# A change to a kernel

A Trainium2 kernel in raw Bass. Each change is traced through the code before it is run; then its result is given, and at the end why.

## The inputs

From the reference program:

~~~python
kernel_name = 'mk_prb_d1_jaxref_r4_c44b06'
~~~

The reference program's inputs, by name, type and shape:

~~~text
L0_attn_x: float32 [2, 2048, 256]
L0_attn_W_Q: float32 [16, 64, 256]
L0_attn_b_Q: float32 [16, 64]
L0_attn_W_K: float32 [16, 64, 256]
L0_attn_b_K: float32 [16, 64]
L0_attn_W_V: float32 [16, 64, 256]
L0_attn_b_V: float32 [16, 64]
L0_attn_W_O: float32 [16, 256, 64]
L0_attn_b_O: float32 [256]
L0_ffn_router_weight: float32 [32, 256]
L0_ffn_e_score_correction_bias: float32 [32]
L0_ffn_gate_up_proj: float32 [32, 256, 256]
L0_ffn_down_proj: float32 [32, 256, 128]
L0_ffn_shared_gate: float32 [512, 256]
L0_ffn_shared_up: float32 [512, 256]
L0_ffn_shared_down: float32 [256, 512]
~~~

## The kernel

This version passes the check below. Parts that the changes do not touch are left out, as marked.

~~~python
from contextlib import ExitStack
import concourse.bass as bass
from concourse import mybir
F32 = mybir.dt.float32
F32R = mybir.dt.float32r
BF16 = mybir.dt.bfloat16
U32 = mybir.dt.uint32
ALU = mybir.AluOpType
ACT = mybir.ActivationFunctionType
AX = mybir.AxisListType
P = 128
B, T, D = 2, 2048, 256
TOK = B * T
NT = TOK // P
DK = D // P
H, DH = 16, 64
E, K = 32, 8
I, SI = 128, 512
CAP = 512
LIMIT, SCALE, EPS = 7.0, 2.5, 1e-5
CH = 512
NC = TOK // CH
TPC = CH // P
NS = T // P
SLOTS = E * CAP
def wait_pos(eng, sem, value):
    if not isinstance(value, int) or value > 0:
        eng.wait_ge(sem, value)
def wait_apart(eng, sem, value, passed):
    if isinstance(value, int):
        wait_pos(eng, sem, value)
    else:
        eng.wait_ge(sem, value)
        eng.sem_inc(passed, 1)
class Memory:
    def __init__(self, nc, stack, tag):
        self.nc, self.stack, self.tag = nc, stack, tag
    def sb(self, name, shape, dt=F32):
        return self.stack.enter_context(self.nc.sbuf_tensor(f"{self.tag}_{name}", shape, dt))
    def ps(self, name, shape, dt=F32):
        return self.stack.enter_context(self.nc.psum_tensor(f"{self.tag}_{name}", shape, dt))
    def sem(self, name):
        return self.stack.enter_context(self.nc.semaphore(f"{self.tag}_{name}"))
    def sems(self, name, n):
        return [self.sem(f"{name}{i}") for i in range(n)]
def project_and_route(nc, io, scr, keep, ahead):
    with ExitStack() as stack:
# ... lines 48 to 51 left out
        xnT = m.sb("xnT", [P, DK, TOK])
        wq = m.sb("wq", [P, DK, H * DH])
        wk = m.sb("wk", [P, DK, H * DH])
        wv = m.sb("wv", [P, DK, H * DH])
        wg = m.sb("wg", [P, DK, SI])
        wu = m.sb("wu", [P, DK, SI])
# ... lines 58 to 60 left out
        bk = m.sb("bk", [P, H // 2])
        bv = m.sb("bv", [P, H * DH])
        bo = m.sb("bo", [P, D])
        eb = m.sb("eb", [P, E])
# ... lines 65 to 133 left out
        XG = NT // 4
        ZR = SLOTS // P // 4
        N_WEIGHTS = 11
        ROUTED = 3
        ZEROS_FIRST = 10
        COUNTS_AT = 7
        EXPERTS_AT = 24
        def qk_units(c):
            for u in range(H):
                yield c * H + u, u, u % 2, u // 2
        @block.sync
        def _(sp):
# ... lines 146 to 159 left out
            def zero_rows(g):
                sp.dma_start(scr["xbuf"].rearrange("(g p r) d -> g p (r d)", p=P, r=4)[g], zeros
                             ).then_inc(zero_stored, 16)
# ... lines 163 to 165 left out
            def store_qk(c):
                for n, u, is_key, pair in qk_units(c):
                    dst = scr["k"].rearrange("(x a) t -> a x t", a=2) if is_key else scr["q"]
                    wait_apart(sp, qk_lo, n + 1, sp_waits)
                    for part, src in ((0, part_hi), (1, part_lo)):
                        sp.dma_start(dst[part, pair * P:(pair + 1) * P, bass.ds(c * CH, CH)],
                                     src[:, u % 4, :].bitcast(F32)).then_inc(qk_stored[u % 4], 16)
                    if isinstance(n, int) and n % 2 and ZEROS_FIRST + n // 2 < ZR:
                        zero_rows(ZEROS_FIRST + n // 2)
            for c in range(ROUTED):
# ... lines 176 to 181 left out
            for t in range(NT):
                if t == EXPERTS_AT:
                    for q in range(2):
                        sp.wait_ge(scattered[q], NT // 2 * K * 16)
                    for e in range(2):
                        load_expert(sp, io, scr, ahead, e, e)
                for half in range(2):
                    n = 2 * t + half
                    wait_apart(sp, v_summed, n + 1, sp_waits)
                    sp.dma_start(scr["v"][half * 8:half * 8 + 8, :, t, :].rearrange("h p c -> p h c"),
                                 v_rows[:, n % 4, :].rearrange("p (h c) -> p h c", c=DH)
                                 ).then_inc(v_stored[n % 4], 16)
            for n in range(4):
# ... lines 195 to 249 left out
        @block.scalar
        def _(act):
            def sigmoid(c):
                act.wait_ge(logits_done, c + 1)
                wait_pos(act, scores_turned, c - 1)
                nc.scalar.activation(score_T[:, c % 2, :], ps[0:E, 6 + c % 2, :], ACT.Sigmoid
                                     ).then_inc(sigmoid_done, 1)
            for c in range(NC):
                for n in (2 * c, 2 * c + 1):
                    act.wait_ge(xt_ready, n + 1)
                    nc.scalar.copy(xnT[:, n % 2, c * CH:(c + 1) * CH], ps[:, n % 4, :]).then_inc(xnT_done, 1)
                if c:
                    sigmoid(c - 1)
            sigmoid(NC - 1)
            for half in range(2):
                act.wait_ge(scores_turned, (half + 1) * NC // 2)
                nc.scalar.copy(score[:, half * 16:half * 16 + 16, :],
                               ps[:, 4 + half, :].rearrange("p (t e) -> p t e", e=E)).then_inc(score_done, 1)
            def qk_high(c):
                for n, u, is_key, pair in qk_units(c):
                    bias = (bk if is_key else bq)[:, pair:pair + 1]
                    act.wait_ge(qk_ready, n + 1)
                    wait_pos(act, qk_stored[u % 4], (c * 4 + u // 4) * 32)
                    nc.scalar.activation(part_hi[:, u % 4, :], ps[:, 4 + u % 4, :], ACT.Identity, bias=bias
                                         ).then_inc(qk_hi, 1)
                    if isinstance(c, int):
                        wait_pos(act, qk_lo, n - 1)
                        nc.scalar.activation(qk_sums[:, u % 2, :], ps[:, 4 + u % 4, :], ACT.Identity, bias=bias
                                             ).then_inc(qk_sum, 1)
            for c in range(ROUTED):
                qk_high(c)
            with act.Fori(0, NC) as c:
                for u in range(4):
                    act.wait_ge(gu_ready, c * 4 + u + 1)
                    nc.scalar.activation(silu_g[:, u % 2, :], ps[:, 2 * (u % 2), :], ACT.Silu
                                         ).then_inc(silu_done, 1)
            with act.Fori(ROUTED, NC) as c:
                qk_high(c)
        @block.vector
        def _(dve):
            nc.vector.memset(zeros, 0.0).then_inc(zero_made, 1)
            for g in range(4):
# ... lines 292 to 302 left out
                for t in tiles:
                    last = nc.vector.tensor_scalar(xn[:, t, :], x_sb[:, t, :], moments[:, t, 0:1],
                                                   rstd[:, t:t + 1], ALU.subtract, ALU.mult)
                    if t % TPC == TPC - 1:
                        last.then_inc(xn_done, 1)
            steps = [0]
            def link(ins):
                steps[0] += 1
                ins.then_inc(route_step, 1)
                dve.wait_ge(route_step, steps[0])
# ... lines 313 to 319 left out
            for t in range(NT):
                last = nc.vector.max(top[:, t, :], key[:, t, :])
            link(last)
            for t in range(NT):
# ... lines 324 to 327 left out
            link(nc.vector.tensor_tensor(mask[:, :, :], ta[:, :, :], key[:, :, :], ALU.not_equal))
            link(nc.vector.tensor_tensor(weight[:, :, :], score[:, :, :], mask[:, :, :], ALU.mult))
            link(nc.vector.tensor_reduce(wsum[:, :], weight[:, :, :], AX.X, ALU.add))
            link(nc.vector.tensor_scalar(wsum[:, :], wsum[:, :], 1e-20, None, ALU.add))
            link(nc.vector.reciprocal(wsum[:, :], wsum[:, :]))
            link(nc.vector.tensor_tensor(weight[:, :, :], weight[:, :, :],
                                         wsum[:, :].unsqueeze(2).to_broadcast([P, NT, E]), ALU.mult))
            nc.vector.tensor_scalar(weight[:, :, :], weight[:, :, :], SCALE, None, ALU.mult)
            dve.wait_ge(counts_done, 1)
            counts = ps[:, 2:4, :].rearrange("p b (t e) -> p (b t) e", e=E)
# ... lines 338 to 347 left out
            link(nc.vector.scalar_tensor_tensor(out=b[:, :, :], in0=a[:, :, :], scalar=float(CAP),
                                                in1=mask[:, :, :], op0=ALU.is_lt, op1=ALU.mult))
            dve.wait_ge(consts_made, 1)
            link(nc.vector.tensor_tensor(a[:, :, :], a[:, :, :], ebase[:, :, :], ALU.add))
            link(nc.vector.tensor_tensor(key[:, :, :], a[:, :, :], b[:, :, :], ALU.mult))
            for t in range(NT):
                last = nc.vector.max(top[:, t, :], key[:, t, :])
            link(last)
            rows = ta[:, 0:K, :].rearrange("p k e -> p (k e)")
            flat = top[:, :, :].rearrange("p t k -> p (t k)")
            link(nc.vector.tensor_scalar(rows, flat, 0.0, spare[:, :], ALU.is_equal, ALU.mult))
            nc.vector.scalar_tensor_tensor(out=keep["index"][:, :, :].rearrange("p t k -> p (t k)"), in0=rows,
                                           scalar=-1.0, in1=flat, op0=ALU.add, op1=ALU.add
                                           ).then_inc(index_done, 1)
            dve.wait_ge(index_done, 1)
            for k in range(K):
                link(nc.vector.tensor_tensor(ta[:, :, :], key[:, :, :],
                                             top[:, :, k:k + 1].to_broadcast([P, NT, E]), ALU.is_equal))
                link(nc.vector.tensor_tensor(tb[:, :, :], ta[:, :, :], weight[:, :, :], ALU.mult))
                nc.vector.tensor_reduce(keep["gain"][:, :, k:k + 1], tb[:, :, :], AX.X, ALU.add)
            def shared(c):
                for u in range(4):
# ... lines 370 to 372 left out
                    nc.vector.tensor_tensor(hid[:, u, :], silu_g[:, u % 2, :], ps[:, 2 * (u % 2) + 1, :],
                                            ALU.mult).then_inc(hid_done, 1)
                dve.wait_ge(down_ready, c + 1)
                wait_pos(dve, base_stored, c * 16)
# ... lines 377 to 385 left out
            with dve.Fori(ROUTED, NC) as c:
                for n, u, is_key, pair in qk_units(c):
                    bias = (bk if is_key else bq)[:, pair:pair + 1]
                    dve.wait_ge(qk_hi, n + 1)
                    nc.vector.scalar_tensor_tensor(out=part_lo[:, u % 4, :], in0=ps[:, 4 + u % 4, :], scalar=bias,
                                                   in1=part_hi[:, u % 4, :].bitcast(F32), op0=ALU.add,
                                                   op1=ALU.subtract).then_inc(qk_lo, 1)
# ... lines 393 to 400 left out
        def _(pe):
            def logits(c):
                pe.wait_ge(xnT_done, 2 * c + 2)
                wait_pos(pe, sigmoid_done, c - 1)
                for k in range(DK):
                    last = nc.tensor.matmul(ps[0:E, 6 + c % 2, :], wr[:, k, :], xnT[:, k, c * CH:(c + 1) * CH],
                                            start=(k == 0), stop=(k == DK - 1))
                last.then_inc(logits_done, 1)
            def turn_scores(c):
                pe.wait_ge(sigmoid_done, c + 1)
                for t in range(c * TPC, (c + 1) * TPC):
                    last = nc.tensor.transpose(ps[:, 4 + t // 16, (t % 16) * E:(t % 16 + 1) * E],
                                               score_T[:, c % 2, t % TPC * P:(t % TPC + 1) * P],
                                               keep["ident"][0:E, 0:E])
                last.then_inc(scores_turned, 1)
# ... lines 416 to 434 left out
            def counts():
                pe.wait_ge(mask_done, 1)
                for h in range(2):
                    nc.tensor.matmul(ps[:, h, :], earlier[:, :], maskb[:, h * 512:(h + 1) * 512],
                                     start=True, stop=True)
                    last = nc.tensor.matmul(ps[:, 2 + h, :], onesb[:, :], maskb[:, h * 512:(h + 1) * 512],
                                            start=True, stop=True)
                last.then_inc(counts_done, 1)
            pe.wait_ge(weights_loaded, N_WEIGHTS * 16)
            pe.wait_ge(score_done, 2)
            def qk(c):
                for n, u, is_key, pair in qk_units(c):
                    w = wk if is_key else wq
                    wait_pos(pe, qk_lo, n - 3)
                    for k in range(DK):
                        last = nc.tensor.matmul(ps[:, 4 + u % 4, :], w[:, k, pair * P:(pair + 1) * P],
                                                xnT[:, k, bass.ds(c * CH, CH)],
                                                start=(k == 0), stop=(k == DK - 1))
                    last.then_inc(qk_ready, 1)
                    if isinstance(c, int) and n == COUNTS_AT:
                        counts()
            def gate_up(c, u):
                wait_pos(pe, hid_done, c * 4 + u - 1)
                for bank, w in ((2 * (u % 2), wg), (2 * (u % 2) + 1, wu)):
                    for k in range(DK):
                        last = nc.tensor.matmul(ps[:, bank, :], w[:, k, u * P:(u + 1) * P],
                                                xnT[:, k, bass.ds(c * CH, CH)],
                                                start=(k == 0), stop=(k == DK - 1))
                last.then_inc(gu_ready, 1)
# ... lines 464 to 488 left out
            for n in range(2 * NT):
                t, half = n // 2, n % 2
                wait_pos(pe, v_summed, n - 3)
                for k in range(DK):
                    last = nc.tensor.matmul(ps[:, n % 4, :], xnT[:, k, t * P:(t + 1) * P],
                                            wv[:, k, half * 512:(half + 1) * 512],
                                            start=(k == 0), stop=(k == DK - 1))
                last.then_inc(v_ready, 1)
def load_expert(sp, io, scr, ahead, e, q):
    sp.dma_start(ahead["xe"][:, q, :, :], scr["xbuf"][bass.ds(e * CAP, CAP), :]
                 .rearrange("(t p) d -> p t d", p=P)).then_inc(ahead["loaded"][q], 16)
    sp.dma_start(ahead["gu"][:, q, :, :], io["gu"][bass.ds(e, 1), :, :, :]
                 .rearrange("a p k o -> p (a k) o")).then_inc(ahead["loaded"][q], 16)
    sp.dma_start(ahead["dn"][:, q, :], io["dn"][bass.ds(e, 1), :, :]
                 .rearrange("a p d -> p (a d)")).then_inc(ahead["loaded"][q], 16)
def run_experts(nc, io, scr, keep, ahead, start):
    with ExitStack() as stack:
        m = Memory(nc, stack, "ex")
        ps = m.ps("ps", [P, 8, CH])
        CT = CAP // P
# ... lines 509 to 531 left out
            def load(i):
                for q in range(2):
                    e = 2 * i + q
                    wait_apart(sp, turned, 2 * i + q - 1, sp_waits)
                    wait_apart(sp, gu_ready, 2 * i + q - 1, sp_waits)
                    wait_apart(sp, dn_kept, 2 * i + q - 1, sp_waits)
                    load_expert(sp, io, scr, ahead, e, q)
# ... lines 539 to 544 left out
        def _(pool):
            def store(i):
                for q in range(2):
                    e = 2 * i + q
                    wait_apart(pool, ye_done, 2 * i + q + 1, pool_waits)
                    pool.dma_start(scr["ye"][bass.ds(e * CAP, CAP), :].rearrange("(t p) d -> p t d", p=P),
                                   ye[:, q, :, :]).then_inc(stored[q], 16)
            with pool.Fori(0, E // 2) as i:
                store(i)
        @block.scalar
        def _(act):
            def turn(i, q):
                n = 2 * i + q
                act.wait_ge(turned, n + 1)
                nc.scalar.copy(xeT[:, q, :, :], ps[:, 0:2, :]).then_inc(xeT_done, 1)
            def down(i, q):
                n = 2 * i + q
                act.wait_ge(down_ready, n + 1)
                wait_pos(act, stored[q], i * 16)
                nc.scalar.copy(ye[:, q, :, :].rearrange("p t d -> p (t d)"),
                               ps[:, 2:4, :].rearrange("p b c -> p (b c)")).then_inc(ye_done, 1)
            def silu(i, q):
                n = 2 * i + q
                act.wait_ge(gate_done, n + 1)
                nc.scalar.activation(silu_g[:, q, :], gate[:, q, :], ACT.Silu).then_inc(silu_done, 1)
            for q in range(2):
                turn(0, q)
                silu(0, q)
            def both(i):
                for q in range(2):
                    turn(i, q)
                    down(i - 1, q)
                    silu(i, q)
            both(1)
            with act.Fori(2, E // 2) as i:
                both(i)
            for q in range(2):
                down(E // 2 - 1, q)
        @block.vector
        def _(dve):
            def hidden(i):
                for q in range(2):
# ... lines 587 to 590 left out
                    nc.vector.tensor_scalar(gate[:, q, :], ps[:, 4 + 2 * q, :], LIMIT, None, ALU.min
                                            ).then_inc(gate_done, 1)
                    nc.vector.tensor_scalar(up[:, q, :], ps[:, 5 + 2 * q, :], LIMIT, -LIMIT, ALU.min, ALU.max
                                            ).then_inc(up_done, 1)
                    dve.wait_ge(up_done, n + 1)
                    dve.wait_ge(silu_done, n + 1)
                    nc.vector.tensor_tensor(hid[:, q, :], silu_g[:, q, :], up[:, q, :], ALU.mult
                                            ).then_inc(hid_done, 1)
            hidden(0)
            with dve.Fori(1, E // 2) as i:
                hidden(i)
        @block.tensor
        def _(pe):
            def turn(i, q):
                pe.wait_ge(loaded[q], i * 48 + 48)
                wait_pos(pe, xeT_done, 2 * i + q)
                for k in range(DK):
                    for t in range(CT):
                        last = nc.tensor.transpose(ps[:, k, t * P:(t + 1) * P],
                                                   xe[:, q, t, k * P:(k + 1) * P], keep["ident"][:, :])
                last.then_inc(turned, 1)
            def gate_up(i, q):
                n = 2 * i + q
                pe.wait_ge(xeT_done, n + 1)
                wait_pos(pe, up_done, n - 1)
                for side in range(2):
                    for k in range(DK):
                        last = nc.tensor.matmul(ps[:, 4 + 2 * q + side, :], gu[:, q, k, side * I:(side + 1) * I],
                                                xeT[:, q, k, :], start=(k == 0), stop=(k == DK - 1))
                last.then_inc(gu_ready, 1)
            def down(i, q):
                n = 2 * i + q
                pe.wait_ge(hid_done, n + 1)
                pe.wait_ge(dn_kept, n + 1)
                wait_pos(pe, ye_done, n)
                for t in range(CT):
                    last = nc.tensor.matmul(ps[:, 2 + t // 2, (t % 2) * D:(t % 2 + 1) * D],
                                            hid[:, q, t * P:(t + 1) * P], dn_old[:, q, :], start=True, stop=True)
                last.then_inc(down_ready, 1)
            for q in range(2):
                turn(0, q)
                gate_up(0, q)
            def both(i):
                for q in range(2):
                    turn(i, q)
                    down(i - 1, q)
                    gate_up(i, q)
            both(1)
            with pe.Fori(2, E // 2) as i:
                both(i)
            for q in range(2):
                down(E // 2 - 1, q)
GT = 4
TILES = T // P
GROUPS = TILES // GT
QD = P // 32
MOVED = 14
TURNED = NS - MOVED
PV_LAG = 2 * GT + 1
OUT_LAG = 3 * GT + 2
LAST = OUT_LAG + TILES
PV_PLACES = ((12, 16), (0, 4), (4, 8), (8, 12))
FETCHED = {2: (0, 2), 6: (2, 5), 10: (5, 8)}
SCALED = {6: (0, 2), 10: (2, 5), 14: (5, 8)}
ADDED = {8: (0, 2), 12: (2, 5), 15: (5, 8)}
RING = 4
FIRST_TILES = (14, 15, 13, 12)
ACROSS = (0, 2, 1, 3)
EARLY = ((0, 2), (4, 6))
LATE = (2, 4)
PV_BANK, TURN_BANK = 6, 7
def load_q(sp, scr, start, b, h, g):
    for part, dst in ((0, start["q_hh"]), (1, start["q_ll"])):
        src = scr["q"][part, bass.ds(h * DH, DH), b * T + g * CH:b * T + (g + 1) * CH]
        sp.dma_start(dst[:, g % 2, :].bitcast(F32), src.unsqueeze(1).to_broadcast([DH, 2, CH])
                     ).then_inc(start["q_loaded"][g % 2], 16)
def load_k(sp, scr, start, b, h, side, part):
    keys = slice(part * T // 2, (part + 1) * T // 2)
    sp.dma_start(start["k_hl"][:, side, keys].bitcast(F32),
                 scr["k"][bass.ds(h * P, P), b * T + part * T // 2:b * T + (part + 1) * T // 2]
                 ).then_inc(start["k_loaded"][side], 16)
def attend(nc, io, scr, keep, ahead, start):
    with ExitStack() as stack:
        m = Memory(nc, stack, "at")
        ps = m.ps("ps", [P, 8, CH])
        q_hh, q_ll, k_hl, q_loaded, k_loaded = (start[name] for name in ("q_hh", "q_ll", "k_hl",
                                                                         "q_loaded", "k_loaded"))
        v = m.sb("v", [P, NS, DH])
        wo = ahead["dn"]
        oT = ahead["xe"][:, 0, :, :].rearrange("p t d -> p (t d)").rearrange("p (g c) -> p g c", c=CH)
        prob = m.sb("prob", [P, 2, T])
        blocks = m.sb("blocks", [P, 2, QD, GT, MOVED, 32])
        moved = m.sb("moved", [P, 2, QD, GT, MOVED, 32])
        turned_sb = m.sb("turned_sb", [P, 2, TURNED, QD, GT, 32])
        acc = start["acc"]
        half_max = m.sb("half_max", [P, 2, 2])
        neg_max = m.sb("neg_max", [P, 2])
        half_sum = m.sb("half_sum", [P, TILES, 2])
        total = m.sb("total", [P, TILES])
        inv = m.sb("inv", [P, TILES])
        g_index = m.sb("g_index", [P, K], U32)
        g_gain = m.sb("g_gain", [P, K])
        rows_first = ahead["gu"][:, :, :, :].rearrange("p q k o -> p (q k) o")
        rows_last = ahead["xe"][:, 1, :, :]
        scaled_sb = m.sb("scaled", [P, RING, D])
        v_loaded = m.sems("v_loaded", GT)
        wo_loaded = m.sems("wo_loaded", 2)
        early_scored = m.sem("early_scored")
        late_scored = m.sem("late_scored")
        max_step = m.sem("max_step")
        max_done = m.sem("max_done")
        early_exp = m.sem("early_exp")
        late_exp = m.sem("late_exp")
        blocks_done = m.sem("blocks_done")
        exchanged = m.sems("exchanged", 2)
        diag_done = m.sem("diag_done")
        turned = m.sem("turned")
        copied = m.sem("copied")
        pv_done = m.sem("pv_done")
        oT_done = m.sem("oT_done")
        sum_step = m.sem("sum_step")
        inv_done = m.sem("inv_done")
        projected = m.sem("projected")
        scaled = m.sem("scaled")
        added = m.sem("added")
        base_loaded = m.sems("base_loaded", 4)
        first_stored = m.sems("first_stored", 4)
        out_stored = m.sem("out_stored")
        g_staged = m.sem("g_staged")
        gathered = m.sems("gathered", 3)
        g_scaled = m.sem("g_scaled")
        g_added = m.sem("g_added")
        sp_waits, pool_waits, act_waits = m.sem("sp_waits"), m.sem("pool_waits"), m.sem("act_waits")
        block = stack.enter_context(nc.Block())
        def slots(b, h):
            single = isinstance(h, tuple) and len(h) == 1
            i, u = (0, 0) if single else h if isinstance(h, tuple) else (0, h)
            h = h[0] if single else 2 * i + u
            head = b * H + h
            pair, side = b * (H // 2) + i + u // 2, u % 2
            opens = b == 0 and isinstance(h, int) and h == 0
            for s in range(LAST if b == B - 1 and isinstance(h, int) and h == H - 1 else TILES):
                tile = head * TILES + s
                back = [(s - 1) // GT, (s - PV_LAG) // GT, (s - OUT_LAG) // GT]
                turn = not opens or s >= 1
                pv = not opens or s >= PV_LAG
                out = not opens or s >= OUT_LAG
                yield dict(
                    s=s, h=h, head=head, tile=tile, scores=s < TILES, side=side, pair=pair,
                    out_side=1 - side if s < OUT_LAG else side, out_pair=pair - 1 if s < OUT_LAG and not side else pair,
                    diag=(head * GROUPS + (s - 5) // GT, (s - 5) // GT % 2, (s - 5) % GT)
                    if (not opens or s >= 5) and s < TILES + 5 and (s - 5) % GT < 2 else None,
                    turn=(head * GROUPS + back[0], back[0] % 2, (s - 1) % GT) if turn and s <= TILES else None,
                    late=(not opens or s >= 2) and s <= TILES + 1,
                    pv=(head * GROUPS + back[1], back[1] % GROUPS, (s - PV_LAG) % GT)
                    if pv and s < PV_LAG + TILES else None,
                    out=(head * GROUPS + back[2], back[2] % GROUPS, (s - OUT_LAG) % GT, s < OUT_LAG)
                    if out and s < OUT_LAG + TILES else None)
        def over_heads(eng, body):
            for b in range(B):
                for s in slots(b, 0):
                    body(b, 0, s)
                with nc.Fori(0, H // 2 - 1, engines=[eng.engine], hint_back_edge=True) as i:
                    for u in (1, 2):
                        for s in slots(b, (i, u)):
                            body(b, (i, u), s)
                for s in slots(b, H - 1):
                    body(b, H - 1, s)
        def over_single_heads(eng, body):
            for b in range(B):
                for s in slots(b, 0):
                    body(b, 0, s)
                with nc.Fori(1, H - 1, engines=[eng.engine], hint_back_edge=True) as h:
                    for s in slots(b, (h,)):
                        body(b, (h,), s)
                for s in slots(b, H - 1):
                    body(b, H - 1, s)
        def exchanges(head, g):
            return (head * (GROUPS // 2) + g // 2 + 1) * (QD * (QD - 1) * 16)
        @block.sync
        def _(sp):
            def next_q(b, h, g):
                group = (b * H + h) * GROUPS + g
                wait_apart(sp, late_scored, GT * (group - 1), sp_waits)
                load_q(sp, scr, start, b, h, g)
            def next_k(b, h, side, part):
                wait_apart(sp, late_scored, (b * H + h - 1) * TILES, sp_waits)
                load_k(sp, scr, start, b, h, side, part)
            def load_v(b, h, place):
                wait_apart(sp, pv_done, GT * ((b * H + h) * GROUPS - 1) + place + 1, sp_waits)
                first, end = PV_PLACES[place]
                sp.dma_start(v[:, first:end, :],
                             scr["v"][bass.ds(h, 1), :, b * NS + first:b * NS + end, :]
                             .rearrange("a p t c -> p (a t) c")).then_inc(v_loaded[place], 16)
            def load_wo(b, h, side):
                wait_apart(sp, projected, (b * H + h - 1) * TILES + 1, sp_waits)
                sp.dma_start(wo[:, side, :], io["wo"][bass.ds(h, 1), :, :].rearrange("a p d -> p (a d)")
                             ).then_inc(wo_loaded[side], 16)
            def exchange(b, h, g):
                group = (b * H + h) * GROUPS + g
                wait_apart(sp, pv_done, GT * (group - 1), sp_waits)
                wait_apart(sp, blocks_done, GT * (group + 1), sp_waits)
                for turn in range(1, QD):
                    for r, c in zip(ACROSS, ACROSS[turn:] + ACROSS[:turn]):
                        sp.dma_start(moved[c * 32:(c + 1) * 32, g % 2, r, :, :, :],
                                     blocks[r * 32:(r + 1) * 32, g % 2, c, :, :, :]
                                     ).then_inc(exchanged[g % 2], 16)
            def load_base(b, q):
                tiles = slice(q * GT, (q + 1) * GT)
                if b:
                    sp.wait_ge(first_stored[q], 16)
                elif q == GROUPS // 2:
                    for side in range(2):
                        sp.wait_ge(start["ye_stored"][side], E // 2 * 16)
                sp.dma_start(acc[:, tiles, :], scr["base"][:, b * TILES + q * GT:b * TILES + (q + 1) * GT, :]
                             ).then_inc(base_loaded[q], 16)
            def store_first(q):
                sp.wait_ge(added, (H - 1) * TILES + (q + 1) * GT)
                sp.dma_start(io["out"][q * GT * P:(q + 1) * GT * P, :].rearrange("(t p) d -> p t d", p=P),
                             acc[:, q * GT:(q + 1) * GT, :]).then_inc(first_stored[q], 16)
            def renew(b, h, step):
                if not isinstance(h, int) or h > 0:
                    return
                if b == 0:
                    load_base(0, step)
                if b == 1:
                    store_first(step)
                    if step:
                        load_base(1, step - 1)
                    if step == GROUPS - 1:
                        load_base(1, step)
            def store_out(b):
                for t in range(TILES):
                    sp.wait_ge(added, ((b + 1) * H - 1) * TILES + t + 1)
                    sp.dma_start(io["out"][(b * TILES + t) * P:(b * TILES + t + 1) * P, :], acc[:, t, :]
                                 ).then_inc(out_stored, 16)
            def head_loads(b, h, side, before, following):
# ... lines 828 to 835 left out
                load_wo(b, h, side)
                for place in range(1, GT):
                    load_v(b, h, place)
                next_q(b, h, 3)
                if following is not None:
# ... lines 841 to 848 left out
            for b in range(B):
                head_loads(b, 0, 0, (b - 1, H - 1) if b else None, (b, 1))
                with sp.Fori(0, H // 2 - 1) as i:
                    for u in (1, 2):
                        head_loads(b, 2 * i + u, u % 2, (b, 2 * i + u - 1), (b, 2 * i + u + 1))
                head_loads(b, H - 1, 1, (b, H - 2), (b + 1, 0) if b + 1 < B else None)
            exchange(B - 1, H - 1, GROUPS - 1)
            store_out(B - 1)
# ... lines 857 to 859 left out
        def row(k):
            return rows_first[:, k, :] if k < K // 2 else rows_last[:, k - K // 2, :]
        def wait_gathered(eng, n, slot, passed):
            first, end = FETCHED[slot]
            wait_apart(eng, gathered[slot // GT], n * (end - first) * 16 + (end - first) * 16, passed)
        @block.gpsimd
        def _(pool):
            def fetch(b, s):
                h, n = s["h"], s["head"]
                first, end = FETCHED[s["s"]]
                if first == 0:
                    tile = b * TILES + h
                    nc.gpsimd.tensor_copy(g_index[:, :], keep["index"][:, bass.ds(tile, 1), :]
                                          .rearrange("p a k -> p (a k)"))
                    nc.gpsimd.tensor_copy(g_gain[:, :], keep["gain"][:, bass.ds(tile, 1), :]
                                          .rearrange("p a k -> p (a k)")).then_inc(g_staged, 1)
                    wait_apart(pool, g_staged, n + 1, pool_waits)
# ... lines 877 to 881 left out
            def routed(b, s):
                h, n = s["h"], s["head"]
                first, end = ADDED[s["s"]]
                into = acc[:, bass.ds(h, 1), :].rearrange("p a d -> p (a d)")
                for k in range(first, end):
                    wait_apart(pool, g_scaled, n * K + k + 1, pool_waits)
                    nc.gpsimd.tensor_tensor(into, into, row(k), ALU.add).then_inc(g_added, 1)
                    wait_apart(pool, g_added, n * K + k + 1, pool_waits)
            def diagonal(group, parity, half):
                wait_apart(pool, blocks_done, GT * (group + 1), pool_waits)
                wait_apart(pool, pv_done, GT * (group - 1), pool_waits)
                for r in (2 * half, 2 * half + 1):
                    nc.gpsimd.tensor_copy(moved[r * 32:(r + 1) * 32, parity, r, :, :, :],
                                          blocks[r * 32:(r + 1) * 32, parity, r, :, :, :]).then_inc(diag_done, 1)
                wait_apart(pool, diag_done, QD * group + 2 * half + 2, pool_waits)
            def body(b, h, s):
                i = s["s"]
                if i == 0 and isinstance(h, tuple):
                    for q in range(GROUPS):
                        pool.wait_ge(base_loaded[q], 16 * (b + 1))
                if s["out"]:
                    group, g, j, behind = s["out"]
                    n, t = group * GT + j, g * GT + j
                    if h == 0 and not behind:
                        pool.wait_ge(base_loaded[t // GT], 16 * (b + 1))
                    wait_apart(pool, scaled, n + 1, pool_waits)
                    nc.gpsimd.tensor_tensor(acc[:, t, :], acc[:, t, :], scaled_sb[:, t % RING, :], ALU.add
                                            ).then_inc(added, 1)
                    wait_apart(pool, added, n + 1, pool_waits)
                if h == 0 and i in ADDED:
                    pool.wait_ge(base_loaded[0], 16 * (b + 1))
                if s["pv"] and s["pv"][2] == 0:
                    group, g, _ = s["pv"]
                    tiles = slice(g * GT, (g + 1) * GT)
                    wait_apart(pool, early_exp, GT * (group + 1), pool_waits)
                    nc.gpsimd.tensor_tensor(total[:, tiles], half_sum[:, tiles, 0], half_sum[:, tiles, 1], ALU.add
                                            ).then_inc(sum_step, 1)
                    wait_apart(pool, sum_step, group + 1, pool_waits)
                if i - 3 in FETCHED:
                    wait_gathered(pool, s["head"], i - 3, pool_waits)
                if s["diag"]:
                    diagonal(*s["diag"])
                if i in FETCHED:
                    fetch(b, s)
                if i in ADDED:
                    routed(b, s)
            for q in range(2):
                pool.wait_ge(start["ye_stored"][q], E // 2 * 16)
            over_single_heads(pool, body)
        @block.tensor
        def _(pe):
            def score(s, half):
                i, head, tile = s["s"], s["head"], s["tile"]
                g, j, side = i // GT, i % GT, s["side"]
                if half == 0:
                    if j == 0:
                        pe.wait_ge(q_loaded[g % 2], 32 * (head * 2 + g // 2) + 32)
                    if i == 0:
                        pe.wait_ge(k_loaded[side], 32 * s["pair"] + 32)
                    wait_pos(pe, early_exp, tile - 1)
                    banks, done = EARLY[i % 2], early_scored
                else:
                    wait_pos(pe, late_exp, tile)
                    banks, done = LATE, late_scored
                for u, bank in enumerate(range(*banks)):
                    c = 2 * half + u
                    for q, first in ((q_hh, True), (q_ll, False)):
                        last = nc.tensor.matmul(ps[:, bank, :], q[:, g % 2, j * P:(j + 1) * P],
                                                k_hl[:, side, c * CH:(c + 1) * CH],
                                                start=first, stop=not first)
                last.then_inc(done, 1)
            def transpose(s):
                tile = s["tile"] - 2
                pe.wait_ge(late_exp, tile + 1)
                wait_pos(pe, copied, tile)
                if s["out"]:
                    wait_pos(pe, scaled, s["out"][0] * GT + s["out"][2])
                for j in range(TURNED):
                    t = MOVED + j
                    last = nc.tensor.transpose(ps[:, TURN_BANK, j * P:(j + 1) * P],
                                               prob[:, s["s"] % 2, t * P:(t + 1) * P], keep["ident"][:, :])
                last.then_inc(turned, 1)
            def times_v(s):
                group, g, place = s["pv"]
                parity = g % 2
                tiles = range(*PV_PLACES[place])
                if place == 0:
                    tiles = FIRST_TILES
                    pe.wait_ge(copied, GT * (group + 1))
                    wait_pos(pe, oT_done, group)
                pe.wait_ge(v_loaded[place], 16 * (s["head"] + (1 if s["s"] >= PV_LAG else 0)))
                for n, t in enumerate(tiles):
                    if place == 0 and n == 2:
                        pe.wait_ge(diag_done, QD * (group + 1))
                        pe.wait_ge(exchanged[parity], exchanges(s["head"] - (1 if s["s"] < PV_LAG else 0), g))
                    side = t % 2 * DH
                    p_T = moved[:, parity, :, :, t, :] if t < MOVED else turned_sb[:, parity, t - MOVED, :, :, :]
                    last = nc.tensor.matmul(ps[side:side + DH, PV_BANK, :], v[:, t, :], p_T,
                                            start=(place == 0 and n < 2),
                                            stop=(place == GT - 1 and n >= len(tiles) - 2))
                last.then_inc(pv_done, 1)
            def project(s):
                group, g, j, behind = s["out"]
                n = group * GT + j
                if j == 0:
                    pe.wait_ge(oT_done, group + 1)
                    pe.wait_ge(wo_loaded[s["out_side"]], 16 * s["out_pair"] + 16)
                wait_pos(pe, scaled, n)
                if s["late"]:
                    pe.wait_ge(copied, s["tile"] - 1)
                for side in (0, DH):
                    last = nc.tensor.matmul(ps[side:side + DH, TURN_BANK, 0:D],
                                            oT[:, g % 2, j * P + side:j * P + side + DH], wo[:, s["out_side"], :],
                                            start=True, stop=True)
                last.then_inc(projected, 1)
            def body(b, h, s):
                if s["late"]:
                    transpose(s)
                if s["scores"]:
                    score(s, 0)
                    score(s, 1)
                if s["out"]:
                    project(s)
                if s["pv"]:
                    times_v(s)
            over_heads(pe, body)
        @block.scalar
        def _(act):
            def take(s):
                group, parity, j = s["turn"]
                act.wait_ge(turned, s["tile"])
                wait_pos(act, pv_done, GT * (group - 2) + 1)
                nc.scalar.copy(turned_sb[:, parity, :, :, j, :],
                               ps[:, TURN_BANK, 0:TURNED * P].rearrange("p (t r c) -> p t r c", r=QD, c=32)).then_inc(copied, 1)
            def exponent(s, half):
                i, tile = s["s"], s["tile"]
                wait_pos(act, blocks_done, tile - 1)
                if half == 1:
                    act.wait_ge(max_done, tile + 1)
                    wait_pos(act, turned, tile - 1)
                    banks, done = LATE, late_exp
                else:
                    banks, done = EARLY[i % 2], early_exp
                nc.scalar.activation(prob[:, i % 2, half * 1024:(half + 1) * 1024],
                                     ps[:, banks[0]:banks[1], :].rearrange("p b c -> p (b c)"),
                                     ACT.Exp, bias=neg_max[:, i % 2:i % 2 + 1], scale=DH ** -0.5,
                                     accum_out=half_sum[:, i % TILES, half:half + 1]).then_inc(done, 1)
            def scale_out(s):
                group, g, j, _ = s["out"]
                n, t = group * GT + j, g * GT + j
                act.wait_ge(projected, n + 1)
                if j == 0:
                    act.wait_ge(inv_done, group + 1)
                wait_pos(act, added, n + 1 - (RING if s["s"] >= 2 else 2))
                nc.scalar.activation(scaled_sb[:, t % RING, :], ps[:, TURN_BANK, 0:D], ACT.Identity,
                                     scale=inv[:, t:t + 1]).then_inc(scaled, 1)
            def body(b, h, s):
                if s["out"]:
                    scale_out(s)
                if s["scores"]:
                    exponent(s, 1)
                if s["turn"]:
                    take(s)
                if s["scores"]:
                    exponent(s, 0)
                if s["pv"] and s["pv"][2] == GT - 1:
                    group, g, _ = s["pv"]
                    act.wait_ge(pv_done, GT * (group + 1))
                    wait_pos(act, projected, GT * (group - 1) + 1)
                    nc.scalar.copy(oT[:, g % 2, :].rearrange("p (j r c) -> p r j c", r=QD, c=32),
                                   ps[:, PV_BANK, :].rearrange("p (r j c) -> p r j c", j=GT, c=32)
                                   ).then_inc(oT_done, 1)
                if s["s"] in SCALED:
                    first, end = SCALED[s["s"]]
                    wait_gathered(act, s["head"], s["s"] - 4, act_waits)
                    for k in range(first, end):
                        nc.scalar.activation(row(k), row(k), ACT.Identity, scale=g_gain[:, k:k + 1]
                                             ).then_inc(g_scaled, 1)
            over_single_heads(act, body)
        @block.vector
        def _(dve):
            def maximum(s, half):
                i, tile = s["s"], s["tile"]
                dve.wait_ge(late_scored if half else early_scored, tile + 1)
                banks = LATE if half else EARLY[i % 2]
                nc.vector.tensor_reduce(half_max[:, i % 2, half:half + 1], ps[:, banks[0]:banks[1], :],
                                        AX.XY, ALU.max).then_inc(max_step, 1)
                if half == 1:
                    dve.wait_ge(max_step, 2 * tile + 2)
                    wait_pos(dve, early_exp, tile - 1)
                    nc.vector.tensor_scalar(neg_max[:, i % 2:i % 2 + 1], half_max[:, i % 2, 0:1],
                                            half_max[:, i % 2, 1:2], -(DH ** -0.5), ALU.max, ALU.mult
                                            ).then_inc(max_done, 1)
            def turn_blocks(s):
                group, parity, j = s["turn"]
                g = (s["s"] - 1) // GT % GROUPS
                back = 1 if s["s"] == 0 else 0
                dve.wait_ge(early_exp, s["tile"])
                if j == 0:
                    wait_pos(dve, exchanged[parity], exchanges(s["head"] - back, g) - QD * (QD - 1) * 16)
                    wait_pos(dve, diag_done, QD * (group - 1))
                nc.vector.transpose(blocks[:, parity, :, j, :, :].rearrange("p c t k -> p t c k"),
                                    prob[:, (s["s"] - 1) % 2, 0:MOVED * P].rearrange("p (t c k) -> p t c k", c=QD, k=32)
                                    ).then_inc(blocks_done, 1)
            def body(b, h, s):
                if s["scores"]:
                    maximum(s, 0)
                    maximum(s, 1)
                if s["turn"]:
                    turn_blocks(s)
                if s["pv"] and s["pv"][2] == 3:
                    group, g, _ = s["pv"]
                    tiles = slice(g * GT, (g + 1) * GT)
                    dve.wait_ge(sum_step, group + 1)
                    nc.vector.reciprocal(inv[:, tiles], total[:, tiles]).then_inc(inv_done, 1)
            over_single_heads(dve, body)
def build(nc, io):
    scr = {
        "xbuf": nc.dram_tensor("xbuf", (SLOTS, D), F32, kind="Internal").ap(),
        "ye": nc.dram_tensor("ye", (SLOTS + P, D), F32, kind="Internal").ap(),
        "q": nc.dram_tensor("q_parts", (2, H * DH, TOK), F32, kind="Internal").ap(),
        "k": nc.dram_tensor("k_parts", (H * P, TOK), F32, kind="Internal").ap(),
        "v": nc.dram_tensor("v_rows", (H, P, NT, DH), F32, kind="Internal").ap(),
        "base": nc.dram_tensor("base", (P, NT, D), F32, kind="Internal").ap(),
    }
    with ExitStack() as stack:
        m = Memory(nc, stack, "keep")
        keep = {
            "ident": m.sb("ident", [P, P]),
            "index": m.sb("index", [P, NT, K], U32),
            "gain": m.sb("gain", [P, NT, K]),
        }
        with ExitStack() as across:
            n = Memory(nc, across, "ahead")
            ahead = {
                "xe": n.sb("xe", [P, 2, CAP // P, D]),
                "gu": n.sb("gu", [P, 2, DK, 2 * I]),
                "dn": n.sb("dn", [P, 2, D]),
                "loaded": n.sems("loaded", 2),
            }
            project_and_route(nc, io, scr, keep, ahead)
            start = {
                "q_hh": n.sb("q_hh", [P, 2, CH], F32R),
                "q_ll": n.sb("q_ll", [P, 2, CH], F32R),
                "k_hl": n.sb("k_hl", [P, 2, T], F32R),
                "q_loaded": n.sems("q_loaded", 2),
                "acc": n.sb("acc", [P, TILES, D]),
                "ye_stored": n.sems("ye_stored", 2),
# ... lines 1130 to 1133 left out
def kernel(**inputs):
# ... lines 1135 to 1138 left out
    def halves(w):
        return w.T.reshape(DK, P, -1).transpose(1, 0, 2)
    wo = a["L0_attn_W_O"].transpose(0, 2, 1)
    gu = a["L0_ffn_gate_up_proj"].transpose(0, 2, 1).reshape(E, DK, P, 2 * I)
    laid = {
        "x": a["L0_attn_x"].reshape(TOK, D),
        "wq": halves(a["L0_attn_W_Q"].reshape(H * DH, D)),
        "wk": halves(a["L0_attn_W_K"].reshape(H * DH, D)),
        "wv": halves(a["L0_attn_W_V"].reshape(H * DH, D)),
        "bq": a["L0_attn_b_Q"].reshape(H // 2, P).T,
        "bk": a["L0_attn_b_K"].reshape(H // 2, P).T,
        "bv": a["L0_attn_b_V"].reshape(H * DH),
        "bo": a["L0_attn_b_O"],
        "wo": np.concatenate([wo, wo], axis=1),
# ... lines 1153 to 1162 left out
    for name, v in laid.items():
        v = np.ascontiguousarray(v)
        arrays[f"in_{name}"] = v
        io[name] = nc.dram_tensor(f"in_{name}", v.shape, mybir.dt.from_np(v.dtype), kind="ExternalInput").ap()
    io["out"] = nc.dram_tensor("out", (TOK, D), F32, kind="ExternalOutput").ap()
# ... lines 1168 to 1171 left out
~~~

## The check

Each version is built for the chip and then run in the instruction-level simulator with its race detector on. The run must end, and the outputs must be finite and agree with the reference within bounds. A version can fail by a data race, a semaphore race, a deadlock, NaN or inf, wrong values, a read of memory that it has not written, or a refusal by the build. The simulator fills memory that was never written with NaN and refuses most reads of bytes that still belong to an earlier tile.

## Change 1, to the kernel above

~~~diff
--- before.py
+++ after.py
@@ -644,7 +644,7 @@
 TILES = T // P
 GROUPS = TILES // GT
 QD = P // 32
-MOVED = 14
+MOVED = 15
 TURNED = NS - MOVED
 PV_LAG = 2 * GT + 1
 OUT_LAG = 3 * GT + 2
@@ -654,7 +654,7 @@
 SCALED = {6: (0, 2), 10: (2, 5), 14: (5, 8)}
 ADDED = {8: (0, 2), 12: (2, 5), 15: (5, 8)}
 RING = 4
-FIRST_TILES = (14, 15, 13, 12)
+FIRST_TILES = (15, 14, 13, 12)
 ACROSS = (0, 2, 1, 3)
 EARLY = ((0, 2), (4, 6))
 LATE = (2, 4)
@@ -685,6 +685,8 @@
         acc = start["acc"]
         half_max = m.sb("half_max", [P, 2, 2])
         neg_max = m.sb("neg_max", [P, 2])
+        neg_early = m.sb("neg_early", [P, 2])
+        excess = m.sb("excess", [P, 2])
         half_sum = m.sb("half_sum", [P, TILES, 2])
         total = m.sb("total", [P, TILES])
         inv = m.sb("inv", [P, TILES])
@@ -698,7 +700,7 @@
         early_scored = m.sem("early_scored")
         late_scored = m.sem("late_scored")
         max_step = m.sem("max_step")
-        max_done = m.sem("max_done")
+        join_step = m.sem("join_step")
         early_exp = m.sem("early_exp")
         late_exp = m.sem("late_exp")
         blocks_done = m.sem("blocks_done")
@@ -971,7 +973,7 @@
                     wait_pos(pe, oT_done, group)
                 pe.wait_ge(v_loaded[place], 16 * (s["head"] + (1 if s["s"] >= PV_LAG else 0)))
                 for n, t in enumerate(tiles):
-                    if place == 0 and n == 2:
+                    if place == 0 and n == TURNED:
                         pe.wait_ge(diag_done, QD * (group + 1))
                         pe.wait_ge(exchanged[parity], exchanges(s["head"] - (1 if s["s"] < PV_LAG else 0), g))
                     side = t % 2 * DH
@@ -1017,7 +1019,7 @@
                 i, tile = s["s"], s["tile"]
                 wait_pos(act, blocks_done, tile - 1)
                 if half == 1:
-                    act.wait_ge(max_done, tile + 1)
+                    act.wait_ge(join_step, 3 * tile + 3)
                     wait_pos(act, turned, tile - 1)
                     banks, done = LATE, late_exp
                 else:
@@ -1026,6 +1028,20 @@
                                      ps[:, banks[0]:banks[1], :].rearrange("p b c -> p (b c)"),
                                      ACT.Exp, bias=neg_max[:, i % 2:i % 2 + 1], scale=DH ** -0.5,
                                      accum_out=half_sum[:, i % TILES, half:half + 1]).then_inc(done, 1)
+            def scale_early_max(s):
+                i, tile = s["s"], s["tile"]
+                act.wait_ge(max_step, 2 * tile + 1)
+                nc.scalar.activation(neg_early[:, i % 2:i % 2 + 1], half_max[:, i % 2, 0:1], ACT.Identity,
+                                     scale=DH ** -0.5).then_inc(join_step, 1)
+            def join_max(s):
+                i, tile = s["s"], s["tile"]
+                act.wait_ge(join_step, 3 * tile + 1)
+                act.wait_ge(max_step, 2 * tile + 2)
+                nc.scalar.activation(excess[:, i % 2:i % 2 + 1], half_max[:, i % 2, 1:2], ACT.Relu,
+                                     bias=neg_early[:, i % 2:i % 2 + 1], scale=DH ** -0.5).then_inc(join_step, 1)
+                act.wait_ge(join_step, 3 * tile + 2)
+                nc.scalar.activation(neg_max[:, i % 2:i % 2 + 1], excess[:, i % 2:i % 2 + 1], ACT.Identity,
+                                     bias=neg_early[:, i % 2:i % 2 + 1], scale=-1.0).then_inc(join_step, 1)
             def scale_out(s):
                 group, g, j, _ = s["out"]
                 n, t = group * GT + j, g * GT + j
@@ -1036,9 +1052,12 @@
                 nc.scalar.activation(scaled_sb[:, t % RING, :], ps[:, TURN_BANK, 0:D], ACT.Identity,
                                      scale=inv[:, t:t + 1]).then_inc(scaled, 1)
             def body(b, h, s):
+                if s["scores"]:
+                    scale_early_max(s)
                 if s["out"]:
                     scale_out(s)
                 if s["scores"]:
+                    join_max(s)
                     exponent(s, 1)
                 if s["turn"]:
                     take(s)
@@ -1064,14 +1083,12 @@
                 i, tile = s["s"], s["tile"]
                 dve.wait_ge(late_scored if half else early_scored, tile + 1)
                 banks = LATE if half else EARLY[i % 2]
+                if half == 0:
+                    wait_pos(dve, join_step, 3 * (tile - 2) + 1)
+                else:
+                    wait_pos(dve, join_step, 3 * (tile - 2) + 2)
                 nc.vector.tensor_reduce(half_max[:, i % 2, half:half + 1], ps[:, banks[0]:banks[1], :],
-                                        AX.XY, ALU.max).then_inc(max_step, 1)
-                if half == 1:
-                    dve.wait_ge(max_step, 2 * tile + 2)
-                    wait_pos(dve, early_exp, tile - 1)
-                    nc.vector.tensor_scalar(neg_max[:, i % 2:i % 2 + 1], half_max[:, i % 2, 0:1],
-                                            half_max[:, i % 2, 1:2], -(DH ** -0.5), ALU.max, ALU.mult
-                                            ).then_inc(max_done, 1)
+                                        AX.XY, ALU.max, negate=(half == 0)).then_inc(max_step, 1)
             def turn_blocks(s):
                 group, parity, j = s["turn"]
                 g = (s["s"] - 1) // GT % GROUPS
~~~

### Trace

1. The diff, hunk by hunk.
- `MOVED` 14 to 15, so `TURNED` is 1: shapes of `blocks`, `moved` and `turned_sb`, transposes into bank 7, tiles read in `times_v`.
- `FIRST_TILES` becomes (15, 14, 13, 12): order and `start` flags in bank 6.
- New `neg_early` and `excess`, [P, 2] each.
- `max_done` is replaced by `join_step`.
- `n == 2` becomes `n == TURNED`: place of the diag/exchange waits on PE.
- `exponent(s, 1)` waits on `join_step`.
- New `scale_early_max` and `join_max` on ScalarE; `body` calls them.
- `maximum` loses the self wait, the `early_exp` wait and the `tensor_scalar`; it gains `join_step` waits and `negate=(half == 0)`.

2. Space, in bytes per partition. Keep: 512+1024+1024 = 2560. Ahead: 8192+4096+2048 = 14336. Start: 4096+4096+16384+16384 = 40960. Attend: `v` 4096, `prob` 16384, `blocks` and `moved` 2·4·4·15·32·4 = 61440 each, `turned_sb` 2·1·4·4·32·4 = 4096, `scaled` 4096, small ones 16+8+8+8+128+64+64+32+32 = 360; sum 151912. Total 209768. The Trainium skill's SBUF page gives about 208 KiB usable, which leaves about 3224. Rounding nine small tensors up does not use that. Part of the `start` setup is left out, but `attend` reads from `start` only names counted here and semaphores. The semaphore count is unchanged.

3. Do the tiles 0 to 15 each still get a valid source? `t < MOVED` sends 0..14 to `moved`; 15 goes to `turned_sb[:, parity, 0]`. The PE transpose runs j=0 only: t=15, `prob` columns 1920:2048 into bank 7 columns 0:128. `take` reads `0:TURNED*P` = 0:128 as (1, 4, 32), which matches. `nc.vector.transpose` reads `prob` 0:1920 as 15×4×32. Nothing unwritten is read.

4. Bank 6 with place 0: n=0 is t=15, partitions 64..127, start; n=1 is t=14, partitions 0..63, start; n=2, 3 are 13 and 12, accumulating. The PSUM page clears bits per bank and 32-partition quadrant, so the two starts touch separate quadrants. The last two of place 3 are 10 and 11, one per side. Does t=14 read `moved` too early? The wait for `diag_done` and `exchanged[parity]` now sits at n == 1, before it. `pe.wait_ge(copied, GT * (group + 1))` covers t=15.

5. Overwrites of `prob`. The late exponent of tile T writes 1024:2048 after `blocks_done >= T-1` (block transposes through T-2, now reading to 1920) and `turned >= T-1` (PE transposes through T-2). Both readers are covered. `turn_blocks` waits `early_exp >= tile`; ScalarE issues the late exponent before the early one in its FIFO, and PE's late waits bound it as well, so columns 1792:1920 come under the same wait as 1024:1792. `moved` is rewritten only after `pv_done >= GT*(group-1)`, and `turned_sb` after place 0 of group-2, its only reader.

6. The arithmetic. half 0 stores -m0 if `negate` negates the result. Then neg_early = -m0/8; excess = relu(m1/8 - m0/8); neg_max = -excess - m0/8 = -max(m0, m1)/8. That is the old value up to rounding, and both halves use the same bias, so the rounding cancels in the normalisation. The skill does not describe `negate`; negating the result is the reading that fits the name. Relu and Identity are cheap functions, and the ScalarE page puts cheap functions in every table set, the Exp one included. All operands are fp32 [P, 1] in SBUF, legal for ScalarE.

7. Read-after-write on ScalarE. Tile 0: `scale_early_max` waits max_step 1, raises join to 1; `join_max` waits join 1 and max 2, raises to 2, waits 2, raises to 3; `exponent` waits 3. Tile 1: max 3, join 4, 5, 6. Tile 511: max 1023 and 1024, join 1534..1536. Each dependent read waits for the semaphore of the instruction that wrote it. Each increment of `join_step` follows a wait for the previous one, so no wait can be met by a wrong one. `max_step` is raised by one in-order queue.

8. Write-after-read. DVE writes `half_max[.,0]` of tile T after join >= 3(T-2)+1, the end of its only reader in T-2; column 1 after 3(T-2)+2, likewise. For T=2 these are 1 and 2; for T=0 and 1 nothing is needed and `wait_pos` drops the negative values. `neg_early` and `excess` of T-2 are last read by the third activation, and ScalarE waited for 3(T-2)+3. Who replaces the removed `early_exp` wait for `neg_max`? The overwrite follows max_step 2T+2, hence late_scored T+1, hence PE's `late_exp >= T`; and early_scored T+1, hence `early_exp >= T-1`, so both exponents of T-2 have ended.

9. Bank conflicts. ScalarE reads banks 2..3 only after max_step 2T+2, when DVE has left them. It reads the early pair after that too. PE refills an early pair after `early_exp >= T-1`, which follows DVE's reduce of T-2. Bank 7 keeps its `copied` and `scaled` waits.

10. Deadlock: `scale_out(s)` now stands behind the DVE reduce of slot s. That reduce needs PE `score(s, 0)`, which needs transpose(s): late_exp s-1, copied s-2, scaled through slot s-1; all precede in ScalarE's order. `score(s, 0)` comes before `project(s)` on PE, so no circle there. DVE must also finish `turn_blocks(s-1)`. At slot 4G+1 that needs exchange and diagonal of group G-2, with Pool at slot 4G-2.

11. Could SP block that exchange on an output? `store_first(q)` needs `added` from slot 4q+1. Now that needs `turn_blocks` up to slot 4q, formerly 4q-1; the j==0 slots among them end at 4(q-1)+1 in both cases, so no new edge to an exchange arises. `load_wo` needs `projected` at slot 14, which already needed the late exponent of slot 13 and so `turn_blocks(12)`. The order inside `head_loads` is partly left out, but this shift adds nothing to it. The reciprocal at slot 12+4g needs Pool at slot 9+4g, earlier than ScalarE's slot.

12. Weighing. No fault was met. The riskiest new access is ScalarE reading `half_max` that DVE rewrites two tiles later; `wait_pos(dve, join_step, 3 * (tile - 2) + 1)` and its `+ 2` partner close it. Remaining doubts are the meaning of `negate` and the space margin of about 3 KiB. The forecast is a pass.

Verdict before the run: it passes the check (chance of passing: 84 in 100).

### Result

The version passed the check.

## Why change 1 passed

A near version failed with a data race:

~~~text
RaceCondition: Single-core race (core 0)
READ(at_moved) without proper synchronization with prior op WRITE(at_moved) that updates at_exchanged0 to 16, but this READ only waited on at_exchanged0 >= 0. The prior op is SDMA packets on HWDGE queue of SP (qSPDynamicHW) engines 0,1,2,3,4,5,6,7,8,9,10,11,12,13,14,15 (#483 on engine 0).
Prior Instruction I-3116 :  SP DMACopy wait:S[at_blocks_done]>=4 out=[dt.float32@at_moved_set+983040:[[15360, 32], [1, 1920]]] in=[dt.float32@at_blocks_set+3840:[[15360, 32], [1, 1920]]] queue=qSPDynamicHW mode=Copy oob_is_err=True cce_op=AluOpType.bypass single_packet=False ant_dge_precooked=False  update:S[at_exchanged0]+=16
[cut]
~~~

From that version to this one:

~~~diff
--- before.py
+++ after.py
@@ -655,5 +655,5 @@
 ADDED = {8: (0, 2), 12: (2, 5), 15: (5, 8)}
 RING = 4
-FIRST_TILES = (14, 15, 13, 12)
+FIRST_TILES = (15, 14, 13, 12)
 ACROSS = (0, 2, 1, 3)
 EARLY = ((0, 2), (4, 6))
@@ -974,5 +974,5 @@
                 pe.wait_ge(v_loaded[place], 16 * (s["head"] + (1 if s["s"] >= PV_LAG else 0)))
                 for n, t in enumerate(tiles):
-                    if place == 0 and n == 2:
+                    if place == 0 and n == TURNED:
                         pe.wait_ge(diag_done, QD * (group + 1))
                         pe.wait_ge(exchanged[parity], exchanges(s["head"] - (1 if s["s"] < PV_LAG else 0), g))
~~~

The place most easily broken is the first reads of `moved` in `times_v`. With `MOVED = 15`, tile 14 no longer comes from `turned_sb` but from `moved`, which SP's DMAs and Pool's diagonal copies fill. PE must therefore wait on `diag_done` and `exchanged[parity]` before its first tile below 15.

In this version `FIRST_TILES = (15, 14, 13, 12)` puts the only `turned_sb` tile at n = 0, and `if place == 0 and n == TURNED:` places both waits at n = 1, ahead of tile 14.

The near version kept `(14, 15, 13, 12)` and `n == 2`. There n = 0 reads tile 14 from `moved` before either wait. The message fits: a READ of `at_moved` against SP's DMACopy I-3116, which raises `at_exchanged0` to 16, while the read "only waited on at_exchanged0 >= 0". The printed part does not name the reading instruction; the `times_v` matmul on tile 14 is likely, since these lines are all that differs.

In the passing kernel before the change, `MOVED = 14` protected the same lines: tiles 14 and 15 both came from `turned_sb`, covered by `copied`. The rule, that a DMA's data may be read only after its full semaphore count, is on the DMA skill page; the message applies it.

The trace in hindsight. The forecast was right. Step 4 decided it: it asked whether t=14 reads `moved` too early and closed that with the wait at n == 1; the near version's failure confirms this was the live risk.

Step 2's "3224" holds as an approximate margin (about 208 KiB − 209768). Step 7's values for tiles 0, 1 and 511 hold.

Step 6 guessed that `negate` negates the result; the pass is consistent with that reading but does not settle it, since a bias shared by both halves cancels in the normalisation as long as nothing overflows. Step 2 rested partly on left-out `start` lines, and the build accepted the space. Step 11 rested partly on the left-out order inside `head_loads`; the pass shows no deadlock in the simulated run. Behaviour on a chip is not run.

To carry over. When a constant moves a tile from one source buffer to another, check that the consumer's waits for the new source stand before the first read of that tile in issue order.
